# A change to a kernel

A Trainium2 kernel in raw Bass. Each change is traced through the code before it is run; then its result is given, and at the end why.

## The inputs

From the reference program:

~~~python
kernel_name = 'mk_adj_resnorm_d2_adj_128_ea5a1b'
_drawn_inputs = setup_inputs
def setup_inputs(seed: int = 0):
    np.random.seed(seed)
    _w = jnp.asarray
    def _rec_inputs():
        import jax
        import jax.numpy as jnp
        _gk = jax.random.key(seed)
        x = -0.000929 + 1 * jax.random.normal(jax.random.fold_in(_gk, 1), (8192, 128), jnp.float32)
        _w = (1.0 + jnp.arange(8192, dtype=jnp.float32)) ** -0.5
        _w = _w / _w.mean()
        _pij = jnp.clip(0.000488281 * _w[:, None] * _w[None, :], 0.0, 1.0)
        _a = jax.random.uniform(jax.random.fold_in(_gk, 2), (8192, 8192)) < _pij
        _a = jnp.logical_or(_a, jnp.eye(8192, dtype=bool))
        _af = _a.astype(jnp.float32)
        adj = _af
        return x, adj
    x, adj = _rec_inputs()
    def _L0_gnn_setup():
        import jax, jax.numpy as jnp
        import numpy as np
        N = 8192
        F_IN = 128
        F_OUT = 128
        BLOCK = 64
        def _graph_pool(out, adj):
            neg = jnp.asarray(jnp.finfo(out.dtype).min, out.dtype)
            def body(_, adj_blk):
                masked = jnp.where(adj_blk[:, :, None] != 0, out[None, :, :], neg)
                return (None, jnp.max(masked, axis=1))
            _, blocks = jax.lax.scan(body, None, adj.reshape(N // BLOCK, BLOCK, N))
            return blocks.reshape(N, out.shape[-1])
        key = jax.random.key(seed)
        k_in, k_adj, k_w, k_b = jax.random.split(key, 4)
        x = jax.random.normal(k_in, (N, F_IN), dtype=jnp.float32)
        adj = (jax.random.uniform(k_adj, (N, N)) < 0.01).astype(jnp.float32)
        adj = adj.at[jnp.arange(N), jnp.arange(N)].set(1.0)
        stdv = 1.0 / np.sqrt(F_OUT)
        weight = jax.random.uniform(k_w, (F_IN, F_OUT), minval=-stdv, maxval=stdv, dtype=jnp.float32)
        bias = jax.random.uniform(k_b, (F_OUT,), minval=-stdv, maxval=stdv, dtype=jnp.float32)
        return {'input': x, 'adj': adj, 'weight': weight, 'bias': bias}
    _L0_gnn_all = _L0_gnn_setup()
    _L0_gnn_in = {k: v for k, v in _L0_gnn_all.items() if k in ('weight', 'bias', )}
    del _L0_gnn_all
    def _L1_gnn_setup():
        import jax, jax.numpy as jnp
        import numpy as np
        N = 8192
        D = 128
        EPS = 1e-07
        NEG = -1000000000.0
        key = jax.random.key(seed)
        kx, ka, kb = jax.random.split(key, 3)
        x = jax.random.normal(kx, (N, D), dtype=jnp.float32)
        adj = jax.random.randint(ka, (N, N), 0, 2).astype(jnp.float32)
        adj = adj.at[jnp.arange(N), jnp.arange(N)].set(1.0)
        beta = jax.random.uniform(kb, (1,), dtype=jnp.float32)
        return {'x': x, 'adj': adj, 'beta': beta}
    _L1_gnn_all = _L1_gnn_setup()
    _L1_gnn_in = {k: v for k, v in _L1_gnn_all.items() if k in ('beta', )}
    del _L1_gnn_all
    return {
        "x": x,
        "adj": adj,
        "L0_gnn_weight": _L0_gnn_in["weight"],
        "L0_gnn_bias": _L0_gnn_in["bias"],
        "L1_gnn_beta": _L1_gnn_in["beta"],
    }
def setup_inputs(seed=0):
    import zlib
    import numpy as np
    out = dict(_drawn_inputs(seed))
    spreads = {}
    factors = {}
    for name, (base, spread) in spreads.items():
        noise = np.random.default_rng([zlib.crc32(name.encode()), seed]).standard_normal(out[name].shape)
        drawn = base * np.exp(spread * noise) if base else spread * noise
        out[name] = jnp.asarray(drawn.astype(out[name].dtype))
    for name, factor in factors.items():
        out[name] = (out[name] * factor).astype(out[name].dtype)
    return out
~~~

## The kernel

This version passes the check below. Parts that the changes do not touch are left out, as marked.

~~~python
import numpy as np
import concourse.bass as bass
from concourse import mybir
from contextlib import ExitStack
def adj_resnorm_program(nc, x, adj, weight, bias, beta, out):
    fp32, bf16 = mybir.dt.float32, mybir.dt.bfloat16
    u32, i32 = mybir.dt.uint32, mybir.dt.int32
    ALU = mybir.AluOpType
    ACT = mybir.ActivationFunctionType
    AX = mybir.AxisListType
    P = 128
    N, F = adj.shape[0], weight.shape[1]
    TILES = N // P
    SLICE = 512
    SLICES = N // SLICE
    PER = SLICE // P
    SUBS = 4
    SUBW = N // SUBS
    SPS = SUBW // SLICE
    LANES = (8, 8, 4, 2)
    PART_ROW = (0, 16, 32, 64)
    PARTS = len(LANES)
    ENTRIES = PARTS + TILES - 1
    PAIRS = TILES // 2
    COLS = 16
    GR = 16
    QD = 4
    RINGS = 16
    CREDIT = RINGS // 2
    TW = F + 4
    FLAT = ENTRIES * N + 4 * GR
    HC = 4
    CHUNKS = TILES // HC
    LNB = 8
    LN_EPS, COS_EPS = 1e-5, 1e-7
    HP = P // 2
    lists = [nc.dram_tensor(f"lists{i}", [HP, FLAT], u32, kind="Internal").ap() for i in range(2)]
    codes0 = nc.dram_tensor("codes0", [P, SLICE], fp32, kind="Internal").ap()
    tab_h = nc.dram_tensor("tab_h", [N + 1, F], fp32, kind="Internal").ap()
    tab0 = nc.dram_tensor("tab0", [N + 1, F], fp32, kind="Internal").ap()
    tab1 = nc.dram_tensor("tab1", [N + 1, TW], fp32, kind="Internal").ap()
    ctx = ExitStack()
    with ctx:
        def sb(name, shape, dt):
            return ctx.enter_context(nc.sbuf_tensor(name, shape, dt))
        def pb(name, shape, dt):
            return ctx.enter_context(nc.psum_tensor(name, shape, dt))
        def sem(name):
            return ctx.enter_context(nc.semaphore(name))
        big = sb("big", [P, 2 * SUBS * SUBW], fp32)
        row1 = big[:, 0:TILES * TW].rearrange("p (t w) -> p t w", w=TW)
        rows_sb = sb("rows_sb", [P, TILES, F], fp32)
        list_sb = sb("list_sb", [P, N + 3 * GR], u32)
        ofs = sb("ofs", [1, ENTRIES + 1], u32)
        got = sb("got", [P, 2 * RINGS + 1, TW], fp32)
        idx = [[sb(f"idx{i}_{h}", [P, GR], u32) for h in range(2)] for i in range(2)]
        stage = list_sb[:, 0:4 * HC * P].bitcast(fp32).rearrange("p (b t f) -> p b t f", b=4, t=HC)
        squares = list_sb[:, 0:2 * LNB * F].bitcast(fp32).rearrange("p (k f) -> p k f", f=F)
        xs = [stage[:, i] for i in range(2)]
        xT = [stage[:, 2 + i] for i in range(2)]
        pow_id = sb("pow_id", [P, SLICES, P], bf16)
        neg_id = sb("neg_id", [P, P], bf16)
        ident = sb("ident", [P, P], fp32)
        to_row = sb("to_row", [P, PARTS, P], fp32)
# ... lines 65 to 92 left out
        shift = sb("shift", [P, 1], fp32)
        zeros = sb("zeros", [P, TW], fp32)
        zids = sb("zids", [P, 2 * GR], u32)
# ... lines 96 to 98 left out
        ownc = [sb(f"ownc{i}", [P, TW], fp32) for i in range(2)]
        ownl = sb("ownl", [P, PARTS, TW], fp32)
        prod = sb("prod", [P, 2, F], fp32)
        dots = sb("dots", [P, 2], fp32)
        den = sb("den", [P, 2], fp32)
        score = sb("score", [P, 2], fp32)
        expo = sb("expo", [P, 2], fp32)
        diag = sb("diag", [P, 3, P], fp32)
        stats = sb("stats", [P, 2 * LNB, 6], fp32)
        mv = sb("mv", [P, 2 * LNB, 2], fp32)
        nw = sb("nw", [P, 6, 2 * LNB], fp32)
        code = [pb(f"code_ps{i}", [P, SLICE], fp32) for i in range(2)]
        ps_t = pb("ps_t", [P, HC, P], fp32)
        ps_h = pb("ps_h", [P, HC, F], fp32)
        agg = [pb(f"agg{i}", [P, F], fp32) for i in range(2)]
        wsum = [pb(f"wsum{i}", [P, TW], fp32) for i in range(2)]
        consts = sem("consts")
# ... lines 116 to 121 left out
        h_copied = sem("h_copied")
# ... lines 123 to 129 left out
        part_in = sem("part_in")
        list_ready = sem("list_ready")
        list_saving = sem("list_saving")
        list_saved = sem("list_saved")
        ends_saved = sem("ends_saved")
        SUMS, MAXIMA, ATTEND = range(3)
        OWN = 2
        idx_in = [[[sem(f"idx_in{w}_{i}_{h}") for h in range(2)] for i in range(2)] for w in range(3)]
        quad_in = [[sem(f"quad_in{w}_{i}") for i in range(2)] for w in range(3)]
        landed = [sem(f"landed{w}") for w in range(3)]
        used = [sem(f"used{w}") for w in range(3)]
        agg_done = [sem(f"agg_done{i}") for i in range(2)]
        relu_done = [sem(f"relu_done{i}") for i in range(2)]
# ... lines 143 to 151 left out
        own_ready = sem("own_ready")
        score_ready = sem("score_ready")
        score_used = sem("score_used")
        diag_ready = sem("diag_ready")
        diag_used = sem("diag_used")
        sum_done = sem("sum_done")
        sum_used = sem("sum_used")
        block2_done = sem("block2_done")
        out_saved = sem("out_saved")
        zeros_saved = sem("zeros_saved")
        block = ctx.enter_context(nc.Block())
        CONSTS = 9 + 2 + 3 * SLICES + 4 * PARTS + PARTS + 1
        class Count:
            def __init__(self, e, name):
                self.e, self.r = e, e.alloc_register(name)
                e.reg_mov(self.r, 0)
            def value(self, most=1 << 22):
                return self.e.snap(self.r, min_val=0, max_val=most)
            def set(self, v):
                self.e.reg_mov(self.r, v)
            def add(self, n=1):
                self.e.reg_add(self.r, self.r, n)
        def within(v, least, most, why="slots lie within the lists at their longest"):
            return nc.s_assert_within(v, least, most, skip_runtime_bounds_check_because=why)
        def end_of(e, entry):
            return e.value_load(ofs[0:1, entry + 1:entry + 2] if isinstance(entry, int)
                                else ofs[0:1, bass.ds(entry + 1, 1)], min_val=2, max_val=FLAT - 4 * GR)
        def at(buf, t):
            return buf[:, t, :] if isinstance(t, int) else buf[:, bass.ds(t, 1), :].rearrange("p a f -> p (a f)")
        def rows(table, t, ahead, tiles=1):
            if isinstance(t, int):
                return table[t * P + ahead:(t + tiles) * P + ahead, :]
            return table[bass.ds(t * P + ahead, tiles * P), :]
        ids_at = {}
        def load_ids(e, which, pa, start, n, first=True, others=True, told=None):
            ahead, from_ = ids_at[e]
            def half(q, h, first):
                ahead.set(start + q + h * GR)
                if not first:
                    e.wait_ge(used[which], (start + q) // 2 + h * (GR // 2))
                from_.set(ahead.value())
                begin = from_.value(FLAT - 2 * GR)
                for part in range(2):
                    e.dma_start(idx[pa][h][part * HP:(part + 1) * HP, :],
                                lists[part][:, bass.ds(begin, GR)]).then_inc(idx_in[which][pa][h], 16)
                if told:
                    told[pa][h].add()
# ... lines 199 to 213 left out
        def _(sp):
            sp.dma_start(w_sb[:], weight).then_inc(loaded, 16)
            sp.dma_start(bias_sb[:], bias.rearrange("(a f) -> a f", a=1)).then_inc(loaded, 16)
            sp.dma_start(beta_sb[:], beta.rearrange("(a f) -> a f", a=1).to_broadcast([P, 1])).then_inc(loaded, 16)
            def load_tile(t, bank, j):
                for s in range(SUBS):
                    i = bank * SUBS + s
                    if not isinstance(j, int):
                        sp.wait_ge(adj_used, (j - 1) * 2 * SUBS + i + 1)
                    sp.dma_start(big[:, i * SUBW:(i + 1) * SUBW],
                                 rows(adj, t, 0)[:, s * SUBW:(s + 1) * SUBW]).then_inc(adj_in[i], 16)
            load_tile(0, 0, 0)
            load_tile(TILES - 1, 1, 0)
            back = Count(sp, "sp_back")
            back.set(TILES - 1)
            with sp.Fori(1, PAIRS) as j:
                load_tile(j, 0, j)
                back.add(-1)
                load_tile(back.value(TILES - 1), 1, j)
            ids_at[sp] = (Count(sp, "sp_ahead"), Count(sp, "sp_from"))
            sp.wait_ge(adj_used, TILES * SUBS)
            n = TILES // 4
            for c in range(4):
                sp.dma_start(row1[:, c * n:(c + 1) * n, 0:F], x[c * n * P:(c + 1) * n * P, :]
                             .rearrange("(t p) f -> p t f", p=P)).then_inc(x_again, 16)
            sp.wait_ge(list_ready, ENTRIES)
            total = end_of(sp, ENTRIES - 1)
            sp.wait_ge(ends_saved, 32)
            for i in range(2):
                sp.wait_ge(agg_done[i], PAIRS)
            load_ids(sp, MAXIMA, 0, 0, total)
            sp.wait_ge(block1_done, PAIRS // LNB)
            load_ids(sp, ATTEND, 0, 0, total)
            sp.wait_ge(out_saved, 2 * 16 * PAIRS // LNB)
        @block.gpsimd
        def _(pool):
            for m in (ident, pow_id, neg_id, zeros, zids, got):
                pool.memset(m[:], 0.0 if m is not zids else 0).then_inc(consts, 1)
            for m in (ones, to_row, to_lane):
                pool.memset(m[:], 1.0).then_inc(consts, 1)
            pool.wait_ge(consts, 9)
            for m, fill in ((ident, 1.0), (neg_id, -1.0)):
                pool.affine_select(out=m[:], in_=m[:], compare_op=ALU.not_equal, fill=fill, base=0,
                                   pattern=[[-1, P]], channel_multiplier=1).then_inc(consts, 1)
            for s in range(SLICES):
                pool.affine_select(out=pow_id[:, s, :], in_=pow_id[:, s, :], compare_op=ALU.not_equal,
                                   fill=float(1 << s), base=0, pattern=[[-1, P]],
                                   channel_multiplier=1).then_inc(consts, 1)
                pool.memset(bit[:, s:s + 1], 1 << s).then_inc(consts, 1)
                pool.memset(base[:, s:s + 1], float(s * SLICE + 1)).then_inc(consts, 1)
            for p in range(PARTS + 1):
                pool.iota(lane[:, p:p + 1], pattern=[[0, 1]], base=0, channel_multiplier=1).then_inc(consts, 1)
            for sign in (1, -1):
                for p, (n, r) in enumerate(zip(LANES, PART_ROW)):
                    b = n * r if sign > 0 else n - 1 - n * r
                    pool.affine_select(out=to_row[:, p, :], in_=to_row[:, p, :], compare_op=ALU.is_ge, fill=0.0,
                                       base=b, pattern=[[-sign * n, P]], channel_multiplier=sign).then_inc(consts, 1)
                    pool.affine_select(out=to_lane[:, p, :], in_=to_lane[:, p, :], compare_op=ALU.is_ge, fill=0.0,
                                       base=b, pattern=[[sign, P]], channel_multiplier=-sign * n).then_inc(consts, 1)
                if sign > 0:
                    pool.wait_ge(consts, CONSTS - 2 * PARTS)
            issued = [Count(pool, f"issued{i}") for i in range(2)]
            taken = [[Count(pool, f"taken{i}_{h}") for h in range(2)] for i in range(2)]
            def landed_so_far(which, i):
                pool.wait_ge(quad_in[which][(i + 1) % 2], issued[(i + 1) % 2].value() * 64)
                pool.nop().then_inc(landed[which], 1)
            def gather(which, pa, table, width, start, n, q, first, whole):
                def quad(i):
                    h, k0 = i // 4, i % 4 * QD
                    if i % 4 == 0:
                        taken[pa][h].add()
                        pool.wait_ge(idx_in[which][pa][h], taken[pa][h].value() * 32)
                    if not first or i >= 4:
                        pool.wait_ge(used[which], (start + q) // 2 + 2 * i + 2)
                    issued[i % 2].add()
                    for k in range(k0, k0 + QD):
# ... lines 290 to 302 left out
            def all_landed(which):
                for i in range(2):
                    pool.wait_ge(quad_in[which][i], issued[i].value() * 64)
                pool.nop().then_inc(landed[which], 1)
            start, before = Count(pool, "pool_start"), Count(pool, "pool_before")
            pool.wait_ge(h_saved, 16 * CHUNKS)
            pool.wait_ge(zeros_saved, 16 * 3)
            def sums(last_entry, entries, pa):
                pool.wait_ge(list_ready, entries)
                end = end_of(pool, last_entry)
                s = start.value(FLAT - 4 * GR)
                n = within(end - s, 4, FLAT)
                pool.wait_ge(used[SUMS], before.value() // 2 + CREDIT)
                gather(SUMS, pa, tab_h, F, s, n, 0, True, False)
                with pool.If(n > 32):
# ... lines 318 to 345 left out
        def _(pe):
            pe.wait_ge(consts, CONSTS)
            pe.wait_ge(loaded, 48)
            for w in (SUMS, ATTEND):
                for _ in range(CREDIT):
                    pe.nop().then_inc(used[w], 1)
            for _ in range(2):
                pe.nop().then_inc(diag_used, 1)
            def codes(bank, j, c, s):
                for sub in range(SUBS):
                    i = bank * SUBS + sub
                    pe.wait_ge(adj_in[i], j * 16 + 16)
                    high = big[:, i * SUBW:(i + 1) * SUBW].bitcast(bf16)
                    for k in range(SPS):
                        mm = pe.matmul(code[bank][:], pow_id[:, sub * SPS + k, :],
                                       high[:, 2 * SLICE * k + 1:2 * SLICE * (k + 1):2],
                                       start=(sub == 0 and k == 0), stop=(sub == SUBS - 1 and k == SPS - 1))
                    mm.then_inc(adj_used, 1)
                pe.matmul(code[bank][:, c * P:(c + 1) * P], at(pow_id, s), neg_id[:],
                          start=False, stop=True, skip_group_check=True).then_inc(code_ready[bank], 1)
            codes(0, 0, 0, 0)
            def turn(c, i):
                pe.wait_ge(x_in[i], c // 2 * 16 + 16)
                if not (isinstance(c, int) and c == 0):
                    pe.wait_ge(xT_copied, c)
                for k in range(HC):
                    mm = pe.transpose(ps_t[:, k, :], xs[i][:, k, :], ident[:])
                mm.then_inc(x_turned, 1)
            def times_w(c, i):
                pe.wait_ge(xT_copied, c + 1)
                if not (isinstance(c, int) and c == 0):
                    pe.wait_ge(h_copied, c)
                for k in range(HC):
                    mm = pe.matmul(ps_h[:, k, :], xT[i][:, k, :], w_sb[:], start=True, stop=True)
                mm.then_inc(h_done, 1)
            turn(0, 0)
            turn(1, 1)
# ... lines 383 to 388 left out
            end, quads, slots = Count(pe, "pe_end"), Count(pe, "pe_quads"), Count(pe, "pe_slots")
            def add_neighbours(entry, pa, bank, lhsT):
                pe.wait_ge(list_ready, entry + 1)
                until = end_of(pe, entry)
                with pe.Fori(end.value(FLAT - 4 * GR), until, 2):
                    pe.wait_ge(landed[SUMS], slots.value() // QD + quads.value() + 2)
                    k = slots.value() % RINGS + pa * RINGS
                    pe.matmul(agg[bank][:], lhsT, at(got, k)[:, 0:F], start=False, stop=False, skip_group_check=True)
                    pe.matmul(agg[bank][:], lhsT, at(got, k + 1)[:, 0:F], start=False, stop=False,
                              skip_group_check=True).then_inc(used[SUMS], 1)
                    slots.add(2)
                end.set(until)
            def aggregate(t, bank, j, pa, entry):
# ... lines 402 to 405 left out
                else:
                    pe.wait_ge(h_copied, CHUNKS)
                pe.matmul(agg[bank][:], ones[:], bias_sb[:], start=True, stop=False, skip_group_check=True)
                pe.matmul(agg[bank][:], ident[:], at(rows_sb, t), start=False, stop=False, skip_group_check=True)
# ... lines 410 to 418 left out
            codes(1, 0, PER - 1, SLICES - 1)
            def step(v, b, sums=True):
                j = v * PER + b
                pa = b % 2
                pe.wait_ge(code_used[0], j)
                codes(0, j, b, v)
                if sums:
                    aggregate(j - 2, 0, j - 2, pa, (j - 2) * 2 + PARTS - 1)
                pe.wait_ge(code_used[1], j)
                codes(1, j, PER - 1 - b, SLICES - 1 - v)
                if sums:
                    aggregate(TILES + 1 - j, 1, j - 2, pa, (j - 2) * 2 + PARTS)
# ... lines 431 to 438 left out
            for p in range(PARTS):
                pe.wait_ge(part_done, p + 1)
                pe.transpose(ps_t[:, 0, :], pooled[:], ident[:]).then_inc(part_turned, 1)
            pe.wait_ge(pooledT_ready, 1)
            pe.transpose(ps_t[:, 1, :], pooledT[:], ident[:]).then_inc(pooledT_turned, 1)
            pe.wait_ge(block1_done, PAIRS // LNB)
            for p in range(PARTS):
                mm = pe.matmul(ps_h[:, p, :], to_lane[:, p, :], row1[:, 0, 0:F], start=True, stop=True)
                mm = pe.matmul(ps_t[:, p, 0:TW - F], to_lane[:, p, :], row1[:, 0, F:TW], start=True, stop=True)
            mm.then_inc(ownl_done, 1)
            diags = Count(pe, "pe_diags")
            end.set(0)
            def weighted(bank, i, values, start):
                diags.add()
                pe.wait_ge(diag_ready, diags.value())
                mm = pe.matmul(wsum[bank][:, 0:F + 2], diag[:, i, :], values, start=start, stop=False,
                               skip_group_check=True)
                mm.then_inc(diag_used, 1)
            def attend(bank, j, entry):
                if not (isinstance(j, int) and j == 0):
                    pe.wait_ge(sum_used, j * 2 + bank - 1)
                weighted(bank, OWN, ownc[bank][:, 0:F + 2], True)
                entries = range(PARTS) if isinstance(j, int) and j == 0 and bank == 0 else [entry]
                for e in entries:
                    until = end_of(pe, e)
                    with pe.Fori(end.value(FLAT - 4 * GR), until, 2) as s:
                        for i in range(2):
                            weighted(bank, i, at(got, s % RINGS + i)[:, 0:F + 2], False)
                        pe.drain().then_inc(used[ATTEND], 1)
                    end.set(until)
                pe.drain().then_inc(sum_done, 1)
            attend(0, 0, None)
            attend(1, 0, PARTS)
            with pe.Fori(1, PAIRS) as j:
                attend(0, j, j * 2 + PARTS - 1)
                attend(1, j, j * 2 + PARTS)
        @block.scalar
        def _(act):
            def load_x(c, i):
                act.dma_start(xs[i], (x[c * HC * P:(c + 1) * HC * P, :] if isinstance(c, int)
                                      else x[bass.ds(c * (HC * P), HC * P), :])
                              .rearrange("(t p) f -> p t f", p=P)).then_inc(x_in[i], 16)
            def copy_xT(c, i):
                act.wait_ge(x_turned, c + 1)
                act.activation(xT[i], ps_t[:], ACT.Copy).then_inc(xT_copied, 1)
            def copy_h(c):
                act.wait_ge(h_done, c + 1)
                dst = rows_sb[:, c * HC:(c + 1) * HC, :] if isinstance(c, int) else rows_sb[:, bass.ds(c * HC, HC), :]
                act.activation(dst, ps_h[:], ACT.Copy).then_inc(h_copied, 1)
                act.wait_ge(h_copied, c + 1)
                act.dma_start(rows(tab_h, c * HC, 1, HC).rearrange("(t p) f -> p t f", p=P), dst
                              ).then_inc(h_saved, 16)
            load_x(0, 0)
            load_x(1, 1)
            act.wait_ge(consts, CONSTS)
            for table in (tab_h, tab0, tab1):
                act.dma_start(table[0:1, :], zeros[0:1, 0:table.shape[1]]).then_inc(zeros_saved, 16)
            act.wait_ge(code_ready[0], 1)
            act.activation(code0[:], code[0][:], ACT.Copy).then_inc(code_used[0], 1)
            act.wait_ge(code_used[0], 1)
            act.dma_start(codes0, code0[:]).then_inc(code0_saved, 16)
# ... lines 500 to 521 left out
            first = [Count(act, f"act_first{i}") for i in range(2)]
            told = [[Count(act, f"act_told{i}_{h}") for h in range(2)] for i in range(2)]
            act.nop().then_inc(list_saved, 1)
            def save_list(entry, loads=()):
                act.wait_ge(list_ready, entry + 1)
                until = end_of(act, entry)
                first = end.value(FLAT - 4 * GR)
                n = within(until - first, 2, N)
                for i, h in loads:
                    act.wait_ge(idx_in[SUMS][i][h], told[i][h].value() * 32)
                with act.Fori(0, n + GR, GR) as q:
                    to = within(first + q, 0, FLAT - 2 * GR)
                    for part in range(2):
                        act.dma_start(lists[part][:, bass.ds(to, GR)],
                                      list_sb[part * HP:(part + 1) * HP, bass.ds(q, GR)]).then_inc(list_saving, 16)
                    saves.add()
                act.wait_ge(list_saving, saves.value() * 32)
                act.nop().then_inc(list_saved, 1)
                end.set(until)
            def first_ids(pa):
                act.wait_ge(used[SUMS], first[1 - pa].value() // 2 + CREDIT)
                begin, until = start.value(FLAT - 4 * GR), end.value(FLAT - 4 * GR)
                load_ids(act, SUMS, pa, begin, within(until - begin, 4, FLAT), others=False, told=told)
                first[pa].set(begin)
                start.set(until)
            def other_ids(pa):
                begin, until = first[pa].value(FLAT - 4 * GR), first[1 - pa].value(FLAT - 4 * GR)
                load_ids(act, SUMS, pa, begin, within(until - begin, 4, FLAT), first=False, told=told)
            def relu(t, bank, j):
                act.wait_ge(agg_done[bank], j + 1)
                act.activation(at(rows_sb, t), agg[bank][:], ACT.Relu).then_inc(relu_done[bank], 1)
                act.wait_ge(relu_done[bank], j + 1)
                act.dma_start(rows(tab0, t, 1), at(rows_sb, t)).then_inc(tab0_saved, 16)
            for p in range(PARTS):
                save_list(p)
            save_list(PARTS)
            first_ids(0)
            def relus(j):
                relu(j, 0, j)
                relu(TILES - 1 - j, 1, j)
            def step(j, pa, sums=True):
                save_list(j * 2 + PARTS - 1, [(i, h) for i in range(2) for h in range(2)])
                save_list(j * 2 + PARTS)
                first_ids(pa)
                if sums:
                    relus(j - 2)
                other_ids(1 - pa)
            step(1, 1, False)
            with act.Fori(1, PAIRS // 2) as v:
                for pa in range(2):
                    step(v * 2 + pa, pa)
            relus(PAIRS - 2)
# ... lines 574 to 579 left out
            def save_blocks(a, table, src, done, saved, ahead):
                act.wait_ge(done, a + 1)
                for t in (a * LNB, TILES - LNB - a * LNB):
                    if isinstance(t, int):
                        part = src[:, t:t + LNB, :]
                    else:
                        part = src[:, bass.ds(t, LNB), :]
                    act.dma_start(rows(table, t, ahead, LNB).rearrange("(t p) w -> p t w", p=P), part
                                  ).then_inc(saved, 16)
            for a in range(PAIRS // LNB):
                save_blocks(a, tab1, row1, block1_done, tab1_saved, 1)
            sets, diags = Count(act, "act_sets"), Count(act, "act_diags")
            act.nop().then_inc(score_used, 1)
            end.set(0)
            def exponentials(n, spread):
                sets.add()
                act.wait_ge(score_ready, sets.value())
                act.activation(expo[:, 0:n], score[:, 0:n], ACT.Exp, bias=shift[:, 0:1]).then_inc(score_used, 1)
                act.drain()
                for i in range(n):
                    diags.add()
                    act.wait_ge(diag_used, diags.value())
                    act.activation(diag[:, OWN if n == 1 else i, :], spread, ACT.Copy, scale=expo[:, i:i + 1]).then_inc(diag_ready, 1)
                act.drain()
            def attend(bank, j, entry):
                exponentials(1, ident[:])
                part0 = isinstance(j, int) and j == 0 and bank == 0
                for e in (range(PARTS) if part0 else [entry]):
                    until = end_of(act, e)
                    with act.Fori(end.value(FLAT - 4 * GR), until, 2):
                        exponentials(2, to_row[:, e, :] if part0 else ident[:])
                    end.set(until)
            act.wait_ge(params, 2)
            attend(0, 0, None)
            attend(1, 0, PARTS)
            with act.Fori(1, LNB) as j:
                attend(0, j, j * 2 + PARTS - 1)
                attend(1, j, j * 2 + PARTS)
            with act.Fori(1, PAIRS // LNB) as a:
# ... lines 619 to 624 left out
        def _(dve):
# ... lines 626 to 628 left out
            for _ in range(CREDIT):
                dve.nop().then_inc(used[MAXIMA], 1)
            dve.wait_ge(loaded, 48)
            dve.tensor_scalar(den[:, 0:1], beta_sb[:], -1.0, None, ALU.mult)
            dve.drain()
            dve.tensor_tensor(shift[:], beta_sb[:], den[:, 0:1], ALU.min).then_inc(params, 1)
            dve.wait_ge(consts, CONSTS)
            for p, n in enumerate((*LANES, 1)):
                dve.tensor_scalar(lane[:, p:p + 1], lane[:, p:p + 1], n - 1, None, ALU.bitwise_and)
                dve.drain()
                dve.tensor_scalar(first_col[:, p:p + 1], lane[:, p:p + 1], float(SLICE // n), None, ALU.mult)
                dve.drain()
            dve.nop().then_inc(params, 1)
            flat = cand[:].rearrange("p c s -> p (c s)")
            def take_columns(codes, h, remove):
                eight = slice(8 * h, 8 * h + 8)
                dve.max(top[:, eight], codes)
                dve.drain()
                dve.max_index(col[:, eight], top[:, eight], codes)
                dve.drain()
                if remove:
                    drop_columns(codes, h)
            def drop_columns(codes, h):
                dve.match_replace(codes, top[:, 8 * h:8 * h + 8], codes, 0.0)
                dve.drain()
            def expand(part):
                dve.tensor_copy(topi[:], top[:])
                dve.tensor_scalar(colf[:], col[:], first_col[:, part:part + 1], None, ALU.add)
# ... lines 657 to 682 left out
            def emit(slot):
                dve.max(best[:], flat)
                dve.drain()
                dve.tensor_copy(list_sb[:, slot:slot + 8] if isinstance(slot, int)
                                else list_sb[:, bass.ds(slot, 8)], best[:])
                dve.match_replace(flat, best[:], flat, 0.0)
                dve.drain()
            slot = Count(dve, "dve_slot")
            def emit_more():
                emit(slot.value(N - 8))
                slot.add(8)
                dve.tensor_scalar(length[:], length[:], 8.0, None, ALU.add)
                dve.drain()
            def zeros_behind():
                dve.tensor_copy(list_sb[:, bass.ds(slot.value(N), 2 * GR)], zids[:])
            def extract(entry, part, codes, after=None):
                dve.tensor_scalar(is_set[:, 0:codes.shape[1]], codes, 0.0, 0.0, ALU.is_gt, ALU.add,
                                  accum_out=cnt[:, 0:1])
                take_columns(codes, 0, True)
                take_columns(codes, 1, False)
                expand(part)
                most_of_rows()
                dve.wait_ge(list_saved, entry + 1)
                dve.tensor_scalar(lengthi[:], most[0:1, 1:2], 1.0, 1.0, ALU.max, ALU.add)
                dve.memset(list_sb[:, COLS:COLS + 2 * GR], 0)
                dve.drain()
                dve.tensor_scalar(lengthi[:], lengthi[:], 1, 1, ALU.logical_shift_right, ALU.logical_shift_left)
                emit(0)
                dve.tensor_copy(length[:], lengthi[:])
                emit(8)
                columns = dve.value_load(mosti[0:1, 0:1], min_val=0, max_val=N)
                entries = dve.value_load(mosti[0:1, 1:2], min_val=0, max_val=N)
                slot.set(COLS)
                with dve.If(entries > COLS):
                    dve.memset(length[:], float(COLS))
                    dve.drain()
                    with dve.Fori(COLS, entries, 8):
                        emit_more()
                    zeros_behind()
                    dve.drain()
                with dve.If(columns > COLS):
                    with dve.If(entries <= COLS):
                        dve.memset(length[:], float(COLS))
                        dve.drain()
                    drop_columns(codes, 1)
                    with dve.Fori(COLS, columns, COLS):
                        take_columns(codes, 0, True)
                        take_columns(codes, 1, True)
                        expand(part)
                        most_of_rows()
                        ids = dve.value_load(mosti[0:1, 1:2], min_val=0, max_val=N)
                        with dve.Fori(0, ids, 8):
                            emit_more()
                        dve.nop()
                    zeros_behind()
                    dve.drain()
                this, next_ = ((ofs[0:1, entry:entry + 1], ofs[0:1, entry + 1:entry + 2]) if isinstance(entry, int)
                               else (ofs[0:1, bass.ds(entry, 1)], ofs[0:1, bass.ds(entry + 1, 1)]))
                dve.drain()
                dve.tensor_tensor(next_, this, length[:], ALU.add)
                if after is not None:
                    dve.drain().then_inc(after, 1)
                    dve.nop().then_inc(list_ready, 1)
                else:
                    dve.drain().then_inc(list_ready, 1)
            dve.wait_ge(part_in, 16 * PARTS)
            dve.wait_ge(h_copied, CHUNKS)
            for p in range(PARTS):
                extract(p, p, part_code[p][:])
            dve.wait_ge(code_ready[1], 1)
            extract(PARTS, PARTS, code[1][:], code_used[1])
            with dve.Fori(1, PAIRS) as j:
                for bank in range(2):
# ... lines 756 to 769 left out
            T = 2 * LNB
            def tile_of(a, k):
                return (a * LNB + k) if k < LNB else (TILES - LNB - a * LNB + k - LNB)
# ... lines 773 to 787 left out
            end = Count(dve, "dve_end")
            def maximum(entry):
                dve.memset(most2[:], 0.0)
                dve.drain()
# ... lines 792 to 799 left out
            def add_maximum(t, of=pooled):
                dve.drain()
                dve.tensor_tensor(pooled[:], of[:] if of is pooled else of, at(rows_sb, t), ALU.max)
                dve.drain()
                row = at(row1, t)[:, 0:F]
                dve.tensor_tensor(row, row, pooled[:], ALU.add)
# ... lines 806 to 821 left out
            def pair_of_maxima(j):
                maximum(j * 2 + PARTS - 1)
                add_maximum(j)
                maximum(j * 2 + PARTS)
                add_maximum(TILES - 1 - j)
# ... lines 827 to 856 left out
            def give_scores(n, dots, norms, norm):
                dve.tensor_scalar(den[:, 0:n], norms, norm, COS_EPS, ALU.mult, ALU.add)
                dve.drain()
                dve.reciprocal(den[:, 0:n], den[:, 0:n])
                sets.add()
                dve.drain()
                dve.wait_ge(score_used, sets.value())
                dve.scalar_tensor_tensor(score[:, 0:n], dots, beta_sb[:, 0:1], den[:, 0:n], ALU.mult, ALU.mult
                                         ).then_inc(score_ready, 1)
                dve.drain()
            def own_scores(t, bank):
                dve.tensor_copy(ownc[bank][:], at(row1, t))
                dve.drain()
                norm = ownc[bank][:, F:F + 1]
                dve.tensor_tensor(dots[:, 0:1], norm, norm, ALU.mult)
                dve.drain()
                give_scores(1, dots[:, 0:1], norm, norm)
            def scores(entry, own):
                until = end_of(dve, entry)
                with dve.Fori(end.value(FLAT - 4 * GR), until, 2) as s:
                    dve.wait_ge(landed[ATTEND], s // QD + 2)
                    pair = got[:, bass.ds(s % RINGS, 2), :]
                    for i in range(2):
                        dve.scalar_tensor_tensor(prod[:, i, :], pair[:, i, 0:F], 1.0, own[:, 0:F], ALU.mult, ALU.mult,
                                                 accum_out=dots[:, i:i + 1])
                    give_scores(2, dots[:], pair[:, :, F], own[:, F:F + 1])
                end.set(until)
            def finish(t, bank, n):
                dve.wait_ge(sum_done, n + 1)
                dve.reciprocal(nw[:, 5, 0:1], wsum[bank][:, F + 1:F + 2])
                dve.drain()
                row = at(rows_sb, t)
                dve.scalar_tensor_tensor(row, wsum[bank][:, 0:F], nw[:, 5, 0:1], ownc[bank][:, 0:F],
                                         ALU.mult, ALU.add).then_inc(sum_used, 1)
            own_scores(0, 0)
            for p in range(PARTS):
                scores(p, ownl[:, p, :])
            own_scores(TILES - 1, 1)
            finish(0, 0, 0)
            scores(PARTS, ownc[1])
            def pair_of_tiles(j, first=False):
                own_scores(j, 0)
                if not first:
                    finish(TILES - j, 1, j * 2 - 1)
                scores(j * 2 + PARTS - 1, ownc[0])
                own_scores(TILES - 1 - j, 1)
                finish(j, 0, j * 2)
                scores(j * 2 + PARTS, ownc[1])
            def finish_layer1(a):
                j = a * LNB + LNB - 1
                finish(TILES - 1 - j, 1, j * 2 + 1)
                normalise(rows_sb, a)
                dve.nop().then_inc(block2_done, 1)
            with dve.Fori(1, LNB) as j:
                pair_of_tiles(j)
# ... lines 912 to 917 left out
_INS = ["x", "adj", "L0_gnn_weight", "L0_gnn_bias", "L1_gnn_beta"]
def kernel(**inputs):
    import concourse.bacc as bacc
    from concourse.bass_utils import run_bass_kernel_spmd as run
    nc = bacc.Bacc("TRN2", target_bir_lowering=False, num_devices=1)
    arrays = {n: np.ascontiguousarray(inputs[n]) for n in _INS}
    args = [nc.dram_tensor(f"in_{n}", a.shape, mybir.dt.from_np(a.dtype), kind="ExternalInput").ap()
            for n, a in arrays.items()]
    out = nc.dram_tensor("out", inputs["x"].shape, mybir.dt.float32, kind="ExternalOutput").ap()
    adj_resnorm_program(nc, *args, out)
    r = run(nc, [{f"in_{n}": a for n, a in arrays.items()}], core_ids=[0])
    return r.results[0]["out"]
~~~

## The check

Each version is built for the chip and then run in the instruction-level simulator with its race detector on. The run must end, and the outputs must be finite and agree with the reference within bounds. A version can fail by a data race, a semaphore race, a deadlock, NaN or inf, wrong values, a read of memory that it has not written, or a refusal by the build. The simulator fills memory that was never written with NaN and refuses most reads of bytes that still belong to an earlier tile.

## Change 1, to the kernel above

~~~diff
--- before.py
+++ after.py
@@ -54,7 +54,7 @@
         ofs = sb("ofs", [1, ENTRIES + 1], u32)
         got = sb("got", [P, 2 * RINGS + 1, TW], fp32)
         idx = [[sb(f"idx{i}_{h}", [P, GR], u32) for h in range(2)] for i in range(2)]
-        stage = list_sb[:, 0:4 * HC * P].bitcast(fp32).rearrange("p (b t f) -> p b t f", b=4, t=HC)
+        stage = got[:].rearrange("p k w -> p (k w)")[:, 0:4 * HC * P].rearrange("p (b t f) -> p b t f", b=4, t=HC)
         squares = list_sb[:, 0:2 * LNB * F].bitcast(fp32).rearrange("p (k f) -> p k f", f=F)
         xs = [stage[:, i] for i in range(2)]
         xT = [stage[:, 2 + i] for i in range(2)]
@@ -103,7 +103,8 @@
         den = sb("den", [P, 2], fp32)
         score = sb("score", [P, 2], fp32)
         expo = sb("expo", [P, 2], fp32)
-        diag = sb("diag", [P, 3, P], fp32)
+        diag = sb("diag", [P, 2, P], fp32)
+        own_diag = sb("own_diag", [P, 2, P], fp32)
         stats = sb("stats", [P, 2 * LNB, 6], fp32)
         mv = sb("mv", [P, 2 * LNB, 2], fp32)
         nw = sb("nw", [P, 6, 2 * LNB], fp32)
@@ -133,7 +134,6 @@
         list_saved = sem("list_saved")
         ends_saved = sem("ends_saved")
         SUMS, MAXIMA, ATTEND = range(3)
-        OWN = 2
         idx_in = [[[sem(f"idx_in{w}_{i}_{h}") for h in range(2)] for i in range(2)] for w in range(3)]
         quad_in = [[sem(f"quad_in{w}_{i}") for i in range(2)] for w in range(3)]
         landed = [sem(f"landed{w}") for w in range(3)]
@@ -160,7 +160,7 @@
         out_saved = sem("out_saved")
         zeros_saved = sem("zeros_saved")
         block = ctx.enter_context(nc.Block())
-        CONSTS = 9 + 2 + 3 * SLICES + 4 * PARTS + PARTS + 1
+        CONSTS = 8 + 2 + 3 * SLICES + 4 * PARTS + PARTS + 1
         class Count:
             def __init__(self, e, name):
                 self.e, self.r = e, e.alloc_register(name)
@@ -247,11 +247,11 @@
             sp.wait_ge(out_saved, 2 * 16 * PAIRS // LNB)
         @block.gpsimd
         def _(pool):
-            for m in (ident, pow_id, neg_id, zeros, zids, got):
+            for m in (ident, pow_id, neg_id, zeros, zids):
                 pool.memset(m[:], 0.0 if m is not zids else 0).then_inc(consts, 1)
             for m in (ones, to_row, to_lane):
                 pool.memset(m[:], 1.0).then_inc(consts, 1)
-            pool.wait_ge(consts, 9)
+            pool.wait_ge(consts, 8)
             for m, fill in ((ident, 1.0), (neg_id, -1.0)):
                 pool.affine_select(out=m[:], in_=m[:], compare_op=ALU.not_equal, fill=fill, base=0,
                                    pattern=[[-1, P]], channel_multiplier=1).then_inc(consts, 1)
@@ -349,8 +349,7 @@
             for w in (SUMS, ATTEND):
                 for _ in range(CREDIT):
                     pe.nop().then_inc(used[w], 1)
-            for _ in range(2):
-                pe.nop().then_inc(diag_used, 1)
+            pe.nop().then_inc(diag_used, 1)
             def codes(bank, j, c, s):
                 for sub in range(SUBS):
                     i = bank * SUBS + sub
@@ -446,25 +445,28 @@
                 mm = pe.matmul(ps_h[:, p, :], to_lane[:, p, :], row1[:, 0, 0:F], start=True, stop=True)
                 mm = pe.matmul(ps_t[:, p, 0:TW - F], to_lane[:, p, :], row1[:, 0, F:TW], start=True, stop=True)
             mm.then_inc(ownl_done, 1)
-            diags = Count(pe, "pe_diags")
             end.set(0)
-            def weighted(bank, i, values, start):
-                diags.add()
-                pe.wait_ge(diag_ready, diags.value())
-                mm = pe.matmul(wsum[bank][:, 0:F + 2], diag[:, i, :], values, start=start, stop=False,
-                               skip_group_check=True)
-                mm.then_inc(diag_used, 1)
+            place, first, second = Count(pe, "pe_place"), Count(pe, "pe_first"), Count(pe, "pe_second")
+            def weighted(bank, weights, values, start=False):
+                return pe.matmul(wsum[bank][:, 0:F + 2], weights, values, start=start, stop=False,
+                                 skip_group_check=True)
             def attend(bank, j, entry):
                 if not (isinstance(j, int) and j == 0):
                     pe.wait_ge(sum_used, j * 2 + bank - 1)
-                weighted(bank, OWN, ownc[bank][:, 0:F + 2], True)
+                pe.wait_ge(own_ready, j * 2 + bank + 1)
+                weighted(bank, own_diag[:, bank, :], ownc[bank][:, 0:F + 2], True)
                 entries = range(PARTS) if isinstance(j, int) and j == 0 and bank == 0 else [entry]
                 for e in entries:
                     until = end_of(pe, e)
                     with pe.Fori(end.value(FLAT - 4 * GR), until, 2) as s:
-                        for i in range(2):
-                            weighted(bank, i, at(got, s % RINGS + i)[:, 0:F + 2], False)
-                        pe.drain().then_inc(used[ATTEND], 1)
+                        place.set(s % RINGS)
+                        first.set(s + 1)
+                        second.set(s + 2)
+                        pe.wait_ge(diag_ready, first.value())
+                        weighted(bank, diag[:, 0, :], at(got, place.value(RINGS - 2))[:, 0:F + 2]).then_inc(diag_used, 1)
+                        pe.wait_ge(diag_ready, second.value())
+                        weighted(bank, diag[:, 1, :], at(got, place.value(RINGS - 2) + 1)[:, 0:F + 2]
+                                 ).then_inc(used[ATTEND], 1)
                     end.set(until)
                 pe.drain().then_inc(sum_done, 1)
             attend(0, 0, None)
@@ -525,16 +527,23 @@
             def save_list(entry, loads=()):
                 act.wait_ge(list_ready, entry + 1)
                 until = end_of(act, entry)
-                first = end.value(FLAT - 4 * GR)
-                n = within(until - first, 2, N)
+                begin = end.value(FLAT - 4 * GR)
+                n = within(until - begin, 2, N)
                 for i, h in loads:
                     act.wait_ge(idx_in[SUMS][i][h], told[i][h].value() * 32)
-                with act.Fori(0, n + GR, GR) as q:
-                    to = within(first + q, 0, FLAT - 2 * GR)
-                    for part in range(2):
-                        act.dma_start(lists[part][:, bass.ds(to, GR)],
-                                      list_sb[part * HP:(part + 1) * HP, bass.ds(q, GR)]).then_inc(list_saving, 16)
-                    saves.add()
+                for part in range(2):
+                    act.dma_start(lists[part][:, bass.ds(begin, 2 * GR)],
+                                  list_sb[part * HP:(part + 1) * HP, 0:2 * GR]).then_inc(list_saving, 16)
+                saves.add()
+                with act.If(n > GR):
+                    with act.Fori(2 * GR, n + GR, GR) as q:
+                        to = within(begin + q, 0, FLAT - 2 * GR)
+                        for part in range(2):
+                            act.dma_start(lists[part][:, bass.ds(to, GR)],
+                                          list_sb[part * HP:(part + 1) * HP, bass.ds(q, GR)]).then_inc(list_saving, 16)
+                        saves.add()
+                    act.nop()
+                act.nop()
                 act.wait_ge(list_saving, saves.value() * 32)
                 act.nop().then_inc(list_saved, 1)
                 end.set(until)
@@ -561,10 +570,12 @@
                 relu(TILES - 1 - j, 1, j)
             def step(j, pa, sums=True):
                 save_list(j * 2 + PARTS - 1, [(i, h) for i in range(2) for h in range(2)])
+                if sums:
+                    relu(j - 2, 0, j - 2)
                 save_list(j * 2 + PARTS)
+                if sums:
+                    relu(TILES + 1 - j, 1, j - 2)
                 first_ids(pa)
-                if sums:
-                    relus(j - 2)
                 other_ids(1 - pa)
             step(1, 1, False)
             with act.Fori(1, PAIRS // 2) as v:
@@ -588,27 +599,36 @@
                                   ).then_inc(saved, 16)
             for a in range(PAIRS // LNB):
                 save_blocks(a, tab1, row1, block1_done, tab1_saved, 1)
-            sets, diags = Count(act, "act_sets"), Count(act, "act_diags")
+            sets = Count(act, "act_sets")
             act.nop().then_inc(score_used, 1)
             end.set(0)
-            def exponentials(n, spread):
+            def exponentials(n, score_set):
+                act.drain()
+                act.wait_ge(score_ready, score_set.value())
+                act.activation(expo[:, 0:n], score[:, 0:n], ACT.Exp, bias=shift[:, 0:1]).then_inc(score_used, 1)
+            def attend(bank, j, entry):
+                part0 = isinstance(j, int) and j == 0 and bank == 0
                 sets.add()
-                act.wait_ge(score_ready, sets.value())
-                act.activation(expo[:, 0:n], score[:, 0:n], ACT.Exp, bias=shift[:, 0:1]).then_inc(score_used, 1)
+                exponentials(1, sets)
                 act.drain()
-                for i in range(n):
-                    diags.add()
-                    act.wait_ge(diag_used, diags.value())
-                    act.activation(diag[:, OWN if n == 1 else i, :], spread, ACT.Copy, scale=expo[:, i:i + 1]).then_inc(diag_ready, 1)
-                act.drain()
-            def attend(bank, j, entry):
-                exponentials(1, ident[:])
-                part0 = isinstance(j, int) and j == 0 and bank == 0
+                if not (isinstance(j, int) and j == 0):
+                    act.wait_ge(sum_done, j * 2 + bank - 1)
+                act.activation(own_diag[:, bank, :], ident[:], ACT.Copy, scale=expo[:, 0:1]).then_inc(own_ready, 1)
                 for e in (range(PARTS) if part0 else [entry]):
                     until = end_of(act, e)
-                    with act.Fori(end.value(FLAT - 4 * GR), until, 2):
-                        exponentials(2, to_row[:, e, :] if part0 else ident[:])
+                    spread = to_row[:, e, :] if part0 else ident[:]
+                    with act.Fori(end.value(FLAT - 4 * GR), until, 2) as s:
+                        sets.add()
+                        last0.set(s // 2 + 1)
+                        last1.set(s // 2 + CREDIT)
+                        exponentials(2, sets)
+                        act.drain()
+                        act.wait_ge(diag_used, last0.value())
+                        act.activation(diag[:, 0, :], spread, ACT.Copy, scale=expo[:, 0:1]).then_inc(diag_ready, 1)
+                        act.wait_ge(used[ATTEND], last1.value())
+                        act.activation(diag[:, 1, :], spread, ACT.Copy, scale=expo[:, 1:2]).then_inc(diag_ready, 1)
                     end.set(until)
+            last0, last1 = Count(act, "act_last0"), Count(act, "act_last1")
             act.wait_ge(params, 2)
             attend(0, 0, None)
             attend(1, 0, PARTS)
@@ -746,7 +766,6 @@
                 else:
                     dve.drain().then_inc(list_ready, 1)
             dve.wait_ge(part_in, 16 * PARTS)
-            dve.wait_ge(h_copied, CHUNKS)
             for p in range(PARTS):
                 extract(p, p, part_code[p][:])
             dve.wait_ge(code_ready[1], 1)
@@ -863,19 +882,23 @@
                 dve.wait_ge(score_used, sets.value())
                 dve.scalar_tensor_tensor(score[:, 0:n], dots, beta_sb[:, 0:1], den[:, 0:n], ALU.mult, ALU.mult
                                          ).then_inc(score_ready, 1)
-                dve.drain()
             def own_scores(t, bank):
+                dve.drain()
                 dve.tensor_copy(ownc[bank][:], at(row1, t))
                 dve.drain()
                 norm = ownc[bank][:, F:F + 1]
                 dve.tensor_tensor(dots[:, 0:1], norm, norm, ALU.mult)
                 dve.drain()
                 give_scores(1, dots[:, 0:1], norm, norm)
+            place, quad = Count(dve, "dve_place"), Count(dve, "dve_quad")
             def scores(entry, own):
                 until = end_of(dve, entry)
                 with dve.Fori(end.value(FLAT - 4 * GR), until, 2) as s:
-                    dve.wait_ge(landed[ATTEND], s // QD + 2)
-                    pair = got[:, bass.ds(s % RINGS, 2), :]
+                    place.set(s % RINGS)
+                    quad.set(s // QD + 2)
+                    dve.drain()
+                    dve.wait_ge(landed[ATTEND], quad.value())
+                    pair = got[:, bass.ds(place.value(RINGS - 2), 2), :]
                     for i in range(2):
                         dve.scalar_tensor_tensor(prod[:, i, :], pair[:, i, 0:F], 1.0, own[:, 0:F], ALU.mult, ALU.mult,
                                                  accum_out=dots[:, i:i + 1])
@@ -883,25 +906,25 @@
                 end.set(until)
             def finish(t, bank, n):
                 dve.wait_ge(sum_done, n + 1)
-                dve.reciprocal(nw[:, 5, 0:1], wsum[bank][:, F + 1:F + 2])
+                dve.reciprocal(nw[:, 5, bank:bank + 1], wsum[bank][:, F + 1:F + 2])
                 dve.drain()
                 row = at(rows_sb, t)
-                dve.scalar_tensor_tensor(row, wsum[bank][:, 0:F], nw[:, 5, 0:1], ownc[bank][:, 0:F],
+                dve.scalar_tensor_tensor(row, wsum[bank][:, 0:F], nw[:, 5, bank:bank + 1], ownc[bank][:, 0:F],
                                          ALU.mult, ALU.add).then_inc(sum_used, 1)
             own_scores(0, 0)
             for p in range(PARTS):
                 scores(p, ownl[:, p, :])
             own_scores(TILES - 1, 1)
+            scores(PARTS, ownc[1])
             finish(0, 0, 0)
-            scores(PARTS, ownc[1])
             def pair_of_tiles(j, first=False):
                 own_scores(j, 0)
+                scores(j * 2 + PARTS - 1, ownc[0])
                 if not first:
                     finish(TILES - j, 1, j * 2 - 1)
-                scores(j * 2 + PARTS - 1, ownc[0])
                 own_scores(TILES - 1 - j, 1)
+                scores(j * 2 + PARTS, ownc[1])
                 finish(j, 0, j * 2)
-                scores(j * 2 + PARTS, ownc[1])
             def finish_layer1(a):
                 j = a * LNB + LNB - 1
                 finish(TILES - 1 - j, 1, j * 2 + 1)
~~~

### Trace

1. Hunks in order.
 - `stage` moves from `list_sb` to `got`.
 - `diag` goes from 3 to 2 blocks, and `own_diag` [P,2,P] is new; `OWN` goes.
 - `CONSTS` and the Pool wait drop by one with the `got` memset.
 - PE gives one `diag_used` credit. Its `weighted`/`attend` use `own_ready`, `place`, `first`, `second`, and release by the matmuls.
 - ACT `save_list` writes 32 columns first, then loops under an `If`.
 - The relus of a step are split around the second save and precede `first_ids`.
 - ACT `attend` uses `last0`, `last1`, `own_diag`, `sum_done`.
 - DVE drops its `h_copied` wait, moves drains, adds `place`/`quad`, uses `nw[:, 5, bank]`, and puts `finish` after `scores`.

2. `stage` on `got`. It covers 4*4*128 = 2048 fp32 of 33*132 = 4356 columns, slots 0 to 15 in part. Do gathers overwrite it while it is in use? Pool runs `pool.wait_ge(h_saved, 16 * CHUNKS)` before its first gather. Each save follows `h_copied`, which follows `h_done`, which follows the reads of `xT`, and `xT` follows those of `xs`. The memset that would have raced with `load_x` is gone. Closed.

3. The removed memset: 8 memsets remain (5 + 3), and `CONSTS` falls by exactly one. Does anything read unwritten `got`? PE's sums read `[:, 0:F]` behind `landed[SUMS]`. Attention reads F+2 columns, and column F on DVE, after gathers from the TW-wide `tab1`. The bodies of `gather` and `maximum` are left out, so their widths cannot be checked; a maximum over F columns needs no more than the gather of `tab0` brings. No printed line reads an unlanded slot.

4. `list_sb` now starts unwritten. `extract` writes columns 0:8, 8:16 and 16:48 before `list_ready`. The first save reads 0:32. For n=24, the loop gives q=32 (<40) and reads 32:48; `slot` is 24 and `zeros_behind` covers 24:56. For general n = `slot`, the last read ends below n+32, where the zeros end. Covered.

5. Dropped DVE wait on `h_copied`. It protected the staging in `list_sb`. Emission still waits `list_saved >= entry + 1`; the first such increment is a later ACT nop. The earlier part of `extract` reads `part_code`, behind `part_in`. The allocations of `cand` and `part_code` are left out; no printed line ties them to the h phase.

6. `save_list` counts. For n=2 or 16: formerly q=0,16, now one pair of 32-column DMAs and one `saves.add()`, 32 increments. For n=24: two adds, 64 increments, four DMAs. The wait of `saves.value() * 32` agrees. The DMAs of one call have disjoint columns; the next list's overlap with this tail follows the full wait. Loads reading the tail are met by the `told` waits at each step's first save, and no load is issued between the two saves.

7. Relus earlier: can ACT wait for a sum whose ids it has yet to load? At j=2, `relu(0, 0, 0)` needs `agg_done[0] >= 1`. Pair 0's first ids were loaded before step 1, the rest by `other_ids(0)` in step 1, and pair 1's first ids too. PE reaches that aggregate after `codes(0, 2, ...)`, needing only `code_used[0] >= 2`, given by pair 1's extraction. The bank 1 aggregate needs `code_used[1] >= 2`, also from pair 1. Besides, `first_ids(0)` already demanded that pair 0 be consumed (`first[1]//2 + 8`). `TILES + 1 - j` equals `TILES - 1 - (j-2)`. A middle step is the same shifted. No cycle.

8. Diagonal handshake, m = s//2.
 - ACT waits `diag_used >= m+1`: one credit plus m first matmuls. It waits `used[ATTEND] >= m+8`: eight credits plus m second matmuls.
 - At m=0 these are 1 and 8, both met; at m=5, 6 and 13.
 - ACT's increments of `diag_ready` reach 2m+1 and 2m+2; PE waits s+1 and s+2. The own block no longer counts there.
 - Does `used` release `got` before DVE has read it? The second matmul follows `diag_ready`, after `score_ready`, after drains behind the `prod` reads and the `norms` read. The first matmul completes before the second, since the Trainium skill states that matmuls complete in program order. Both slots are free.

9. Own block, n = 2j+bank. ACT's `own_ready` count after attend n is n+1, PE's wait. Overwriting `own_diag[bank]` waits `sum_done >= n-1`, that is attend n-2 drained on PE. `ownc[bank]` reaches PE through score, exp and `own_ready`. `own_ready` was already declared; no printed line increments it elsewhere.

10. `expo` hazards. `exponentials` begins with `act.drain()`, so earlier readers of `expo` are complete; a drain follows the exp before its columns serve as scale. `score` is guarded by `score_used`, with one initial credit and one increment per set.

11. DVE drains. The one at the end of `give_scores` moves to the start of each `scores` trip and of `own_scores`. `finish` in between writes `nw` and `rows_sb`, not `dots` or `den`. Its columns of `nw` differ per bank; its own drain separates reciprocal from use and completes the preceding finish. `normalise` is left out; its direct predecessor is the same finish as before.

12. Order of finishes: `sum_used` after finish n is n+1. Start: own 0, scores 0, own 1, scores 1, finish 0. Pair 1: own 2, scores 2, finish 1, own 3, scores 3, finish 2. PE attend 2 waits `sum_used >= 1`, given; attend 3 waits 2, given by finish 1 before own 3. Last block: finish 126, then finish 127 from `finish_layer1`. `ownc[0]` is rewritten by own 2 after finish 0, `ownc[1]` by own 3 after finish 1. While PE fills `wsum[0]`, DVE reads `wsum[1]`, separate tensors, whose alternating use is needed in both orders. No cycle or overwrite.

13. Space and registers: SBUF grows by 512 bytes, small. `place.value(RINGS - 2) + 1` peaks at 15 of 33 slots. `last0`/`last1` are bound before `attend` is called. A few more registers are held per engine; no printed line shows a shortage.

14. Weighing: no fault is found. The riskiest new access is ACT's rewrite of `diag[:, 1, :]`, closed by `act.wait_ge(used[ATTEND], last1.value())`; the residual doubt is in unseen reads of `got` and other uses of `own_ready`. The forecast is that it passes.

Verdict before the run: it passes the check (chance of passing: 82 in 100).

### Result

The version passed the check.

## Why change 1 passed

A near version failed with a data race:

~~~text
RaceCondition: Single-core race (core 0)
WRITE(nw) without proper synchronization with prior op READ(nw) which is DVE instruction #4272, but this WRITE is only synchronized with DVE instructions through #4271.
Prior Instruction I-10834 : DVE TensorScalarPtr out=[dt.float32@rows_sb_set:R[DVE_tmp_10832][[8192, 128], [1, 128]]] in=[dt.float32@wsum0_set:[[132, 128], [1, 128]], dt.float32@nw_set+80:[[96, 128], [1, 1]], dt.float32@ownc0_set:[[132, 128], [1, 128]]] op0=AluOpType.mult reverse0=False op1=AluOpType.add reverse1=False apply_transpose=False is_tensor_scalar_addr=False is_scalar_tensor_tensor=True is_tensor_tensor_scan=False negate_second_output=False  update:S[sum_used]++1
[cut]
~~~

From that version to this one:

~~~diff
--- before.py
+++ after.py
@@ -907,8 +907,8 @@
             def finish(t, bank, n):
                 dve.wait_ge(sum_done, n + 1)
-                dve.reciprocal(nw[:, 5, 0:1], wsum[bank][:, F + 1:F + 2])
+                dve.reciprocal(nw[:, 5, bank:bank + 1], wsum[bank][:, F + 1:F + 2])
                 dve.drain()
                 row = at(rows_sb, t)
-                dve.scalar_tensor_tensor(row, wsum[bank][:, 0:F], nw[:, 5, 0:1], ownc[bank][:, 0:F],
+                dve.scalar_tensor_tensor(row, wsum[bank][:, 0:F], nw[:, 5, bank:bank + 1], ownc[bank][:, 0:F],
                                          ALU.mult, ALU.add).then_inc(sum_used, 1)
             own_scores(0, 0)
~~~

It could break most easily where two `finish` calls now meet. `pair_of_tiles` used to end with `scores(j * 2 + PARTS, ownc[1])`, whose drains in `give_scores` stood between `finish(j, 0, j * 2)` and the `finish(TILES - 1 - j, 1, j * 2 + 1)` of `finish_layer1`. The change puts `scores` first, so the bank 1 reciprocal follows the bank 0 `scalar_tensor_tensor` with only `dve.wait_ge(sum_done, n + 1)` between, and PE's `sum_done` does not show that the DVE read has ended.

`nw[:, 5, bank:bank + 1]` keeps this right: bank 0 reads column 0 while bank 1 writes column 1, and the following `dve.drain()` completes the earlier read.

In the near version both used `nw[:, 5, 0:1]`. Its message gives the prior read as `nw_set+80` with `wsum0_set` and `ownc0_set`: 5 * 16 = 80, column 0, bank 0. The writer's line is cut off; it is likely the bank 1 reciprocal. The message supplies the rule for this pair: the WRITE must be synchronised with the prior READ on the same engine, and here it reached only #4271, not #4272. The Trainium skill's page on the Vector engine says an unheld next operation starts earlier than the pipeline flush. Whether the near version would go wrong on a chip was not run.

The trace in hindsight. The forecast was right. Step 11 decided it, with "Its columns of `nw` differ per bank" and the drain that completes the preceding finish. Step 12 is false in "Last block: finish 126, then finish 127": with `PAIRS` = 32 the last j is 31, so the numbers are n = 62 and n = 63. Step 14 named the rewrite of `diag[:, 1, :]` as riskiest, while the near version's run points to `nw`. Steps 3, 5 and 11 left parts open on `gather`, `maximum`, the allocations of `cand` and `part_code`, and `normalise`; the pass settles them for the simulator only, as it does the doubt about other uses of `own_ready`.

To carry over. When calls on one engine are reordered or a trailing drain is moved, list every pair that now has no drain or covering wait between its two members, block ends included, and check that a scratch cell read or written by the first is not written by the second, or the reverse.
